# Attention with residual and normalisation, then a gated SiLU MLP

A Trainium2 kernel in raw Bass, and a series of changes to it. Each change is traced through the code, then its result is given.

The kernel first folds the projection weights tile by tile: the tensor engine multiplies `w_raw` by `fold` into PSUM, the scalar engine copies each part into one of two `w_f` slots, and the scalar, vector and Pool engines split it into `w_hi` and `w_lo` with a per-part scale. It then runs `STEPS` attention steps, in which projection, scoring, a maximum-subtracted softmax, value weighting and transposition are spread over the engines at step offsets of up to five. While one batch is processed, the next batch's tokens are transposed and split through `XT_ps`, by `transpose_xn`, `keep_xn` and `low_xn`. Later blocks apply the output projection with residual and normalisation, and a gated MLP over `NBLK` weight blocks. Inside a block, order between engines comes from explicit semaphores, most of whose expected counts are computed from tile and step numbers.

## The inputs

The reference program's inputs, by name, type and shape:

~~~text
x: float32 [16, 128, 1024]
ctx_4096: float32 [16, 128, 1024]
L0_xattn_Wq: float32 [1024, 1024]
L0_xattn_bq: float32 [1024]
L0_xattn_Wk: float32 [1024, 1024]
L0_xattn_bk: float32 [1024]
L0_xattn_Wv: float32 [1024, 1024]
L0_xattn_bv: float32 [1024]
L0_xattn_interference: float32 [16, 4, 4]
L0_xattn_amp: float32 [1]
L0_xattn_Wo: float32 [1024, 1024]
L0_xattn_bo: float32 [1024]
L0_ffn_gate_wq: int32 [3584, 1024]
L0_ffn_gate_scale: float32 [3584]
L0_ffn_up_wq: int32 [3584, 1024]
L0_ffn_up_scale: float32 [3584]
L0_ffn_down_wq: int32 [1024, 3584]
L0_ffn_down_scale: float32 [1024]
~~~

## The kernel

This version passes the check below. Parts that the changes do not touch are left out, as marked.

~~~python
from contextlib import ExitStack
import concourse.bass as bass
from concourse import mybir
F32 = mybir.dt.float32
F32R = mybir.dt.float32r
F16 = mybir.dt.float16
BF16 = mybir.dt.bfloat16
I32 = mybir.dt.int32
ALU = mybir.AluOpType
ACT = mybir.ActivationFunctionType
AX = mybir.AxisListType.X
P = 128
NB = 16
D = 1024
KT = D // P
HEADS, STATES, DK = 16, 4, 16
PAIRS = P // DK
HT = P // (STATES * DK)
VP = 3 * DK + 1
VS = VP + 1
STEPS = NB * KT
SCALE = DK ** -0.5
E_SHIFT = 9.704060527839234
EPS = 1e-5
HID = 3584
FT = HID // P
FB = 2
NBLK = FT // FB
CH = 512
NCH = NB * P // CH
TPC = CH // P
XS = 256.0
TOP = 2.0 ** 13
def until(eng, sem, value):
    if not isinstance(value, int) or value > 0:
        eng.wait_ge(sem, value)
def apart(eng, passed):
    eng.sem_inc(passed, 1)
def program(nc, x, ctx_t, wqkv, b_qk, b_v, mix_rows, amp, wo_t, b_o, gate_w, gate_s, up_w, up_s,
            down_w, down_s, ident_c, pair_mask_c, fold_mask_c, state_eye_c, out):
    ot_scratch = nc.dram_tensor("ot_scratch", (NB, P, KT, P), F32, kind="Internal").ap()
    x1_scratch = nc.dram_tensor("x1_scratch", (NB, P, D), F32, kind="Internal").ap()
    with ExitStack() as ctx:
        def sb(name, shape, dt, scope=ctx):
            return scope.enter_context(nc.sbuf_tensor(name, shape, dt))
        def sem(name):
            return ctx.enter_context(nc.semaphore(name))
        banks = [ctx.enter_context(nc.psum_tensor(f"banks{i}", [P, 2, 512], F32)) for i in range(4)]
# ... lines 49 to 145 left out
        d_scope.close()
        act_passed, dve_passed, pool_passed = sem("act_passed"), sem("dve_passed"), sem("pool_passed")
        pe_passed = sem("pe_passed")
        const_loaded = sem("const_loaded")
        w_loaded = [sem(f"w_loaded{i}") for i in range(6)]
        amp_ready, mix_ready, fold_ready = sem("amp_ready"), sem("mix_ready"), sem("fold_ready")
        bv_wide_ready = sem("bv_wide_ready")
        bias_made, bias_ready = sem("bias_made"), sem("bias_ready")
        w_folded, w_bank_free = sem("w_folded"), sem("w_bank_free")
        w_max_ready, w_all_max_ready = sem("w_max_ready"), sem("w_all_max_ready")
        w_chain, w_hi_ready, v_scaled = sem("w_chain"), sem("w_hi_ready"), sem("v_scaled")
        w_lo_ready, wv_lo_ready = sem("w_lo_ready"), sem("wv_lo_ready")
        q_inv_ready = sem("q_inv_ready")
        ctx_max_ready, ctx_all_max_ready = sem("ctx_max_ready"), sem("ctx_all_max_ready")
# ... lines 160 to 163 left out
        stats_ready, moments_ready = sem("stats_ready"), sem("moments_ready")
        var_ready, rstd_ready, xn_ready = sem("var_ready"), sem("rstd_ready"), sem("xn_ready")
        xn_transposed, xn_hi_ready, xn_lo_ready = sem("xn_transposed"), sem("xn_hi_ready"), sem("xn_lo_ready")
        projected = sem("projected")
# ... lines 168 to 191 left out
        x1_loaded, y_ready, y_stored = [sem("x1_loaded0"), sem("x1_loaded1")], sem("y_ready"), sem("y_stored")
        S_ps, T_ps, QKV_ps = banks[0], banks[1], banks[2]
        PV_ps = banks[3][:, 0, :]
        XT_ps = banks[3][:, 1, 0:P]
        OT_ps = banks[3][:, 1, P:2 * P]
        real = lambda r: not (isinstance(r, int) and r < 0)
        X0_ps = QKV_ps[:].rearrange("p b n -> p (b n)")
        S_flat = S_ps[:].rearrange("p b n -> p (b n)")
        T_flat = T_ps[:].rearrange("p b n -> p (b n)")
        S_pairs = S_flat.rearrange("p (c k) -> p c k", c=PAIRS)
        T_pairs = T_flat.rearrange("p (c k) -> p c k", c=PAIRS)
        PV_pairs = PV_ps[:, 0:PAIRS * VP].rearrange("p (c n) -> p c n", n=VP)
        def pairs_of_tiles(eng, steps):
            steps(0)
            with eng.Fori(1, KT // 2) as i:
                steps(i * 2)
        w_f_tiles = w_f[:].rearrange("p g m (k f) -> p g m k f", f=P)
        w_inv_flat = w_inv[:].rearrange("p j m -> p (j m)")
        def at3(j):
            return slice(3 * j, 3 * j + 3) if isinstance(j, int) else bass.ds(3 * j, 3)
        def at(j):
            return slice(j * P, j * P + P) if isinstance(j, int) else bass.ds(j * P, P)
        ab_scope = ExitStack()
        block = ab_scope.enter_context(nc.Block())
        @block.sync
        def _(sp):
            small = [(ident[:], ident_c), (pair_mask[:], pair_mask_c), (fold_mask[:], fold_mask_c),
                     (state_eye[:], state_eye_c), (mix[:], mix_rows), (bqk_raw[:], b_qk), (bv_raw[:], b_v),
                     (amp_sb[:], amp.partition_broadcast(P))]
            for dst, src in small:
                sp.dma_start(dst, src).then_inc(const_loaded, 16)
            for c in range(3):
                sp.dma_start(w_raw[:, c], wqkv[c]).then_inc(w_loaded[c], 16)
            sp.dma_start(xn[:, 0], x[0]).then_inc(x_loaded[0], 16)
            for c in range(3, 6):
                sp.dma_start(w_raw[:, c], wqkv[c]).then_inc(w_loaded[c], 16)
            sp.dma_start(ctx_raw[:], ctx_t[0]).then_inc(ctx_loaded, 16)
            sp.dma_start(xn[:, 1], x[1]).then_inc(x_loaded[1], 16)
            with sp.Fori(1, KT // 2) as g:
                for c in range(6):
                    sp.wait_ge(w_folded, 6 * g + c - 5)
                    sp.dma_start(w_raw[:, c], wqkv[6 * g + c]).then_inc(w_loaded[c], 16)
            sp.wait_ge(ctx_lo_ready, 1)
            sp.dma_start(ctx_raw[:], ctx_t[1]).then_inc(ctx_loaded, 16)
            def steps(base, batch, ts):
                for t in ts:
                    b, j = batch + t // KT, t % KT
                    if j == 0 and t < 16 and not (isinstance(b, int) and b + 2 >= NB):
                        sp.wait_ge(xn_transposed, KT * b + KT)
                        sp.dma_start(xn[:, t // KT], x[b + 2]).then_inc(x_loaded[t // KT], 16)
                    if j == 5 and t < 16 and not (isinstance(b, int) and b + 2 >= NB):
                        sp.wait_ge(ctx_lo_ready, b + 2)
                        sp.dma_start(ctx_raw[:], ctx_t[b + 2]).then_inc(ctx_loaded, 16)
                    if isinstance(b, int) and t == 8 and b == NB - 1:
                        for c in range(4):
                            sp.dma_start(wo_raw[:, c], wo_t[c]).then_inc(wo_loaded[c], 16)
                        for n in range(2):
                            sp.dma_start(ot_in[:, n], ot_scratch[n].rearrange("p k t -> p (k t)"))\
                              .then_inc(ot_loaded[n], 16)
                    r, w = base + t - 5, (t - 5) % 2
                    if isinstance(r, int) and r < 0:
                        continue
                    rb, rj = batch + (t - 5) // KT, (t - 5) % KT
                    sp.wait_ge(o_t_kept, r + 1)
                    sp.dma_start(ot_scratch[rb, :, rj, :], o_t[:, w]).then_inc(o_t_stored[w], 16)
            steps(0, 0, range(16))
            with sp.Fori(1, NB // 2 - 1) as i:
                steps(i * 16, i * 2, range(16))
            steps(STEPS - 16, NB - 2, range(16))
# ... lines 261 to 264 left out
        def _(pool):
            pool.memset(minus_half[:], -0.5).then_inc(half_ready, 1)
            pool.wait_ge(half_ready, 1)
            def root(n):
                pool.wait_ge(var_ready, n + 1)
                pool.tensor_tensor(rstd[:], var_eps[:], minus_half[:], ALU.pow).then_inc(rstd_ready, 1)
            def ctx_maximum(n):
                pool.wait_ge(ctx_max_ready, n + 1)
                apart(pool, pool_passed)
                pool.partition_all_reduce(ctx_all_max[:], ctx_max[:], P, bass.bass_isa.ReduceOp.max)\
                    .then_inc(ctx_all_max_ready, 1)
            root(0)
            root(1)
            ctx_maximum(0)
            def tiles(j0):
                for g in range(2):
                    j = j0 + g
                    pool.wait_ge(w_max_ready, j + 1)
                    until(pool, w_chain, 6 * j)
                    apart(pool, pool_passed)
                    pool.partition_all_reduce(w_all_max[:], w_part_max[:, g], P, bass.bass_isa.ReduceOp.max)\
                        .then_inc(w_all_max_ready, 1)
                    if real(j - 1):
                        low_v(j - 1, 1 - g)
            def low_v(j, g):
                pool.wait_ge(v_scaled, j + 1)
                apart(pool, pool_passed)
                pool.tensor_tensor(w_lo[:, 2, :, at(j)], w_f_tiles[:, g, 2], w_hi[:, 2, :, at(j)], ALU.subtract)\
                    .then_inc(wv_lo_ready, 1)
            pairs_of_tiles(pool, tiles)
            low_v(KT - 1, 1)
            pool.wait_ge(w_folded, 3 * KT)
            pool.wait_ge(wv_lo_ready, KT)
            pool.wait_ge(w_lo_ready, 2 * KT)
            pool.wait_ge(bias_made, 1)
            pool.memset(v_parts[:, :, :, VP - 1:VP], 1.0).then_inc(ones_ready, 1)
            def steps(base, batch, ts):
                for t in ts:
                    s, b, j = base + t, batch + t // KT, t % KT
                    if t < 16:
                        pool.wait_ge(qk_lo_ready, s + 1)
                        until(pool, scored, s - 1)
                        pool.tensor_tensor(k_wide_lo[:, t % 2],
                                           qk_lo[:, t % 2, 1].bitcast(F32).unsqueeze(1).to_broadcast([P, PAIRS, P]),
                                           pair_mask[:].unsqueeze(2).to_broadcast([P, PAIRS, P]), ALU.mult)\
                            .then_inc(k_wide_lo_ready, 1)
                        pool.wait_ge(v_kept, s + 1)
                        until(pool, attended, s - 3)
                        part = [v_parts[:, t % 4, :, DK * q:DK * (q + 1)] for q in range(3)]
                        whole = v_f[:, t % 2].rearrange("p (c d) -> p c d", d=DK)
                        apart(pool, pool_passed)
                        rest = v_rest[:, t % 2].rearrange("p (c d) -> p c d", d=DK)
                        pool.tensor_copy(part[0], whole).then_inc(v_chain, 1)
                        pool.wait_ge(v_chain, 3 * s + 1)
                        pool.tensor_tensor(rest, whole, part[0], ALU.subtract).then_inc(v_chain, 1)
                        pool.wait_ge(v_chain, 3 * s + 2)
                        apart(pool, pool_passed)
                        pool.tensor_copy(part[1], rest).then_inc(v_chain, 1)
                        pool.wait_ge(v_chain, 3 * s + 3)
                        pool.tensor_tensor(part[2], rest, part[1], ALU.subtract).then_inc(v_split, 1)
                    r = s - 2
                    if not (isinstance(r, int) and r < 0) and t < 18:
                        pool.wait_ge(e_ready, r + 1)
                        pool.wait_ge(e_hi_ready, r + 1)
                        until(pool, attended, r - 1)
                        pool.tensor_tensor(e_lo[:, t % 2], e_f[:, t % 2], e_hi[:, t % 2],
                                           ALU.subtract).then_inc(e_lo_ready, 1)
                    if j == 1 and t < 16 and not (isinstance(b, int) and b + 1 >= NB):
                        ctx_maximum(b + 1)
                    if j == 5 and t < 16 and not (isinstance(b, int) and b + 2 >= NB):
                        root(b + 2)
            steps(0, 0, range(16))
            with pool.Fori(1, NB // 2 - 1) as i:
                steps(i * 16, i * 2, range(16))
            steps(STEPS - 16, NB - 2, range(18))
        @block.scalar
        def _(act):
            act.sem_inc(w_bank_free, 2)
            def tiles(j0):
                for g in range(2):
                    j = j0 + g
                    for m in range(3):
                        n = 3 * j + m
                        act.wait_ge(w_folded, n + 1)
                        until(act, w_lo_ready, 2 * (j - 1))
                        until(act, wv_lo_ready, j - 1)
                        act.activation(w_f_tiles[:, g, m], (S_pairs, T_pairs)[(3 * g + m) % 2], ACT.Copy)\
                           .then_inc(w_bank_free, 1)
                    if real(j - 1):
                        highs(j - 1, 1 - g)
            def highs(j, g):
                act.wait_ge(w_chain, 6 * j + 6)
                apart(act, act_passed)
                for m in range(3):
                    act.activation(w_hi[:, m, :, at(j)], w_f_tiles[:, g, m], ACT.Copy, scale=w_scale[:, g, m:m + 1])\
                       .then_inc(w_hi_ready, 1)
                act.wait_ge(w_hi_ready, 3 * j + 3)
                act.activation(w_f[:, g, 2], w_f[:, g, 2], ACT.Copy, scale=w_scale[:, g, 2:3]).then_inc(v_scaled, 1)
            def keep_xn(n, slot, j, before):
                act.wait_ge(xn_transposed, n + 1)
                if j == 0:
                    until(act, projected, before)
                act.activation(xn_hi[:, slot, j], XT_ps, ACT.Copy).then_inc(xn_hi_ready, 1)
            def keep_ctx(n, slot, before):
                act.wait_ge(ctx_chain, 6 * n + 5)
                until(act, projected, before)
                act.activation(ctx_hi[:, slot], ctx_raw[:], ACT.Copy, scale=ctx_scale[:, 0:1])\
                   .then_inc(ctx_hi_ready, 1)
            tiles(0)
            act.wait_ge(xn_transposed, KT)
            act.activation(xn_hi[:, 0].rearrange("p k t -> p (k t)"), X0_ps, ACT.Copy).then_inc(xn_hi_ready, KT)
            keep_ctx(0, 0, 0)
            with act.Fori(1, KT // 2) as i:
                tiles(i * 2)
            highs(KT - 1, 1)
            act.wait_ge(ctx_chain, 6)
            act.wait_ge(w_lo_ready, 2 * KT)
            act.wait_ge(wv_lo_ready, KT)
            act.wait_ge(q_inv_ready, 1)
            act.wait_ge(bias_ready, 2)
            def steps(base, batch, ts):
                for t in ts:
                    s, b, j = base + t, batch + t // KT, t % KT
                    r = s - 5
                    if not (isinstance(r, int) and r < 0):
                        w = (t - 5) % 2
                        act.wait_ge(o_transposed, r + 1)
                        until(act, o_t_stored[w], 8 * (r - w))
                        act.activation(o_t[:, w], OT_ps, ACT.Copy).then_inc(o_t_kept, 1)
                    if t < 16:
                        act.wait_ge(projected, s + 1)
                        until(act, qk_lo_ready, s - 1)
                        act.activation(qk_f[:, t % 2, 0], QKV_ps[:, t % 2, 0:P], ACT.Identity, scale=q_inv[:, j:j + 1],
                                       bias=bias_qk[:, j, 0:1]).then_inc(qk_kept, 1)
                        act.activation(qk_f[:, t % 2, 1], QKV_ps[:, t % 2, P:2 * P], ACT.Identity,
                                       scale=kv_inv[:, t // KT, j, 0:1], bias=bias_qk[:, j, 1:2]).then_inc(qk_kept, 1)
                        act.wait_ge(qk_kept, 2 * s + 2)
                        until(act, scored, s - 1)
                        act.activation(qk_hi[:, t % 2], qk_f[:, t % 2], ACT.Copy).then_inc(qk_hi_ready, 1)
                        if not (isinstance(b, int) and b + 1 >= NB):
                            keep_xn(s + KT, (t // KT + 1) % 2, j, KT * b)
                            if j == 3:
                                keep_ctx(b + 1, (t // KT + 1) % 2, KT * b)
                    r = s - 2
                    if not (isinstance(r, int) and r < 0) and t < 18:
                        act.wait_ge(s_transposed, r + 1)
                        until(act, attended, r - 1)
                        act.activation(e_hi[:, t % 2], T_pairs, ACT.Exp, bias=E_SHIFT, scale=SCALE)\
                           .then_inc(e_hi_ready, 1)
                        until(act, e_lo_ready, r - 1)
                        act.activation(e_f[:, t % 2], T_pairs, ACT.Exp, bias=E_SHIFT, scale=SCALE)\
                           .then_inc(e_ready, 1)
            steps(0, 0, range(16))
            with act.Fori(1, NB // 2 - 1) as i:
                steps(i * 16, i * 2, range(16))
            steps(STEPS - 16, NB - 2, range(21))
        @block.vector
        def _(dve):
# ... lines 423 to 436 left out
            dve.tensor_tensor(bv_wide[:], bv_raw[:].unsqueeze(2).to_broadcast([P, KT, P]),
                              ident[:, 0:1].unsqueeze(1).to_broadcast([P, KT, P]), ALU.bypass)\
               .then_inc(bv_wide_ready, 1)
            def moments_of(n, slot):
                if isinstance(n, int):
                    dve.wait_ge(x_loaded[slot], 16 * (n // 2 + 1))
                else:
                    dve.wait_ge(x_loaded[slot], 8 * (n - slot + 2))
                for q in range(2):
                    dve.bn_stats(stats[:, q], xn[:, slot, q * 512:(q + 1) * 512]).then_inc(stats_ready, 1)
                dve.wait_ge(stats_ready, 2 * n + 2)
                apart(dve, dve_passed)
                dve.bn_aggr(moments[:], stats[:].rearrange("p a b -> p (a b)")).then_inc(moments_ready, 1)
                dve.wait_ge(moments_ready, n + 1)
                until(dve, rstd_ready, n)
                dve.tensor_scalar(var_eps[:], moments[:, 1:2], EPS, XS ** -2, ALU.add, ALU.mult)\
                   .then_inc(var_ready, 1)
            def normalise(n, slot):
                dve.wait_ge(rstd_ready, n + 1)
                dve.tensor_scalar(xn[:, slot], xn[:, slot], moments[:, 0:1], rstd[:, 0:1],
                                  ALU.subtract, ALU.mult).then_inc(xn_ready, 1)
            def power_of_two(largest, scale, inv, chain, n):
                wide = largest.shape[-1]
                dve.tensor_scalar(binade[:, 0, 0:wide].bitcast(I32), largest.bitcast(I32), 0x7f800000, None,
# ... lines 461 to 464 left out
                dve.wait_ge(chain, 6 * n + 2)
                dve.reciprocal(scale, binade[:, 1, 0:wide]).then_inc(chain, 1)
                dve.wait_ge(chain, 6 * n + 3)
                if not isinstance(n, int):
                    apart(dve, dve_passed)
                dve.tensor_scalar(inv, binade[:, 1, 0:wide], 1 / TOP, None, ALU.mult).then_inc(chain, 1)
                dve.tensor_scalar(scale, scale, TOP, None, ALU.mult).then_inc(chain, 1)
                dve.wait_ge(chain, 6 * n + 5)
            def ctx_maximum(n):
                dve.wait_ge(ctx_loaded, 16 * (n + 1))
                until(dve, ctx_all_max_ready, n)
                dve.tensor_reduce(ctx_max[:], ctx_raw[:].rearrange("p k t -> p (k t)"), AX, ALU.max,
                                  apply_absolute_value=True).then_inc(ctx_max_ready, 1)
# ... lines 478 to 484 left out
            def ctx_low(n, slot):
                dve.wait_ge(ctx_hi_ready, n + 1)
                dve.scalar_tensor_tensor(out=ctx_lo[:, slot], in0=ctx_raw[:], scalar=ctx_scale[:, 0:1],
                                         in1=ctx_hi[:, slot], op0=ALU.mult, op1=ALU.subtract).then_inc(ctx_lo_ready, 1)
            def low_xn(n, slot, j):
                dve.wait_ge(xn_hi_ready, n + 1)
                dve.tensor_tensor(xn_lo[:, slot, j], XT_ps, xn_hi[:, slot, j], ALU.subtract).then_inc(xn_lo_ready, 1)
            def tiles(j0):
                for g in range(2):
                    j = j0 + g
                    dve.wait_ge(w_bank_free, 3 * j + 5)
                    dve.tensor_reduce(w_part_max[:, g], w_f[:, g], AX, ALU.max, apply_absolute_value=True)\
                       .then_inc(w_max_ready, 1)
                    if real(j - 1):
                        lows(j - 1, 1 - g)
                    dve.wait_ge(w_all_max_ready, j + 1)
                    power_of_two(w_all_max[:], w_scale[:, g], w_inv_now[:], w_chain, j)
                    apart(dve, dve_passed)
                    dve.tensor_copy(w_inv_flat[:, at3(j)], w_inv_now[:]).then_inc(w_chain, 1)
            def lows(j, g):
                dve.wait_ge(w_hi_ready, 3 * j + 3)
                apart(dve, dve_passed)
                for m in range(2):
                    dve.scalar_tensor_tensor(out=w_lo[:, m, :, at(j)], in0=w_f_tiles[:, g, m],
                                             scalar=w_scale[:, g, m:m + 1], in1=w_hi[:, m, :, at(j)],
                                             op0=ALU.mult, op1=ALU.subtract).then_inc(w_lo_ready, 1)
            for n in range(2):
                moments_of(n, n)
                normalise(n, n)
                dve.wait_ge(xn_ready, n + 1)
                if n == 0:
                    ctx_maximum(0)
            dve.wait_ge(bias_made, 1)
            dve.tensor_copy(bias_qk[:], QKV_ps[:, 0, 0:2 * KT].rearrange("p (j m) -> p j m", m=2))\
               .then_inc(bias_ready, 1)
            dve.tensor_copy(bias_v[:], banks[3][:].rearrange("p b n -> p (b n)")).then_inc(bias_ready, 1)
            dve.wait_ge(bias_ready, 2)
            tiles(0)
            ctx_scaling(0)
            dve.wait_ge(xn_hi_ready, KT)
            dve.tensor_tensor(xn_lo[:, 0].rearrange("p k t -> p (k t)"), X0_ps,
                              xn_hi[:, 0].rearrange("p k t -> p (k t)"), ALU.subtract).then_inc(xn_lo_ready, KT)
            ctx_low(0, 0)
            with dve.Fori(1, KT // 2) as i:
                tiles(i * 2)
            dve.wait_ge(w_chain, 6 * KT)
            dve.tensor_scalar(q_inv[:], w_inv[:, :, 0], 1 / XS, None, ALU.mult).then_inc(q_inv_ready, 1)
            kv_unscaling(0)
            lows(KT - 1, 1)
            dve.wait_ge(w_lo_ready, 2 * KT)
            dve.wait_ge(wv_lo_ready, KT)
            def steps(base, batch, ts):
                for t in ts:
                    s, b, j = base + t, batch + t // KT, t % KT
                    if t < 16:
                        dve.wait_ge(qk_kept, 2 * s + 2)
                        until(dve, v_split, s - 1)
                        dve.scalar_tensor_tensor(out=v_f[:, t % 2], in0=QKV_ps[:, t % 2, 2 * P:3 * P],
                                                 scalar=kv_inv[:, t // KT, j, 1:2], in1=bias_v[:, j * P:(j + 1) * P],
                                                 op0=ALU.mult, op1=ALU.add).then_inc(v_kept, 1)
                        dve.wait_ge(qk_hi_ready, s + 1)
                        until(dve, scored, s - 1)
                        dve.tensor_tensor(qk_lo[:, t % 2], qk_f[:, t % 2], qk_hi[:, t % 2].bitcast(F32), ALU.subtract)\
                           .then_inc(qk_lo_ready, 1)
                        dve.tensor_tensor(k_wide_hi[:, t % 2],
                                          qk_hi[:, t % 2, 1].bitcast(F32).unsqueeze(1).to_broadcast([P, PAIRS, P]),
                                          pair_mask[:].unsqueeze(2).to_broadcast([P, PAIRS, P]), ALU.mult)\
                           .then_inc(k_wide_hi_ready, 1)
                        if not (isinstance(b, int) and b + 1 >= NB):
                            low_xn(s + KT, (t // KT + 1) % 2, j)
                            if j == 1:
                                ctx_maximum(b + 1)
                            if j == 2:
                                ctx_scaling(b + 1)
                                kv_unscaling((t // KT + 1) % 2)
                            if j == 4:
                                ctx_low(b + 1, (t // KT + 1) % 2)
                    r = s - 1
                    if not (isinstance(r, int) and r < 0) and t < 17:
                        dve.wait_ge(scored, r + 1)
                        until(dve, sm_ready, r - 1)
                        dve.tensor_reduce(neg_max[:, (t - 1) % 2], S_pairs, AX, ALU.max, negate=True)\
                           .then_inc(max_ready, 1)
                        dve.wait_ge(max_ready, r + 1)
                        until(dve, s_transposed, r - 1)
                        dve.tensor_tensor(s_m[:, (t - 1) % 2], S_pairs,
                                          neg_max[:, (t - 1) % 2].unsqueeze(2).to_broadcast([P, PAIRS, P]),
                                          ALU.add).then_inc(sm_ready, 1)
                    r = s - 3
                    if not (isinstance(r, int) and r < 0) and t < 19:
                        w = (t - 3) % 2
                        dve.wait_ge(attended, r + 1)
                        until(dve, o_ready, r - 1)
                        dve.tensor_reduce(o_sum[:, w], PV_pairs[:, :, 0:3 * DK].rearrange("p c (q d) -> p c d q", q=3),
                                          AX, ALU.add).then_inc(o_summed, 1)
                        dve.reciprocal(r_den[:, w], PV_pairs[:, :, VP - 1:VP]).then_inc(den_ready, 1)
                        dve.wait_ge(o_summed, r + 1)
                        dve.wait_ge(den_ready, r + 1)
                        until(dve, o_transposed, r - 1)
                        dve.tensor_tensor(o_tok[:, w].rearrange("p (c d) -> p c d", d=DK), o_sum[:, w],
                                          r_den[:, w].to_broadcast([P, PAIRS, DK]), ALU.mult).then_inc(o_ready, 1)
                    if t < 16 and not (isinstance(b, int) and b + 2 >= NB):
                        if j == 3:
                            moments_of(b + 2, t // KT)
                        if j == 6:
                            normalise(b + 2, t // KT)
            steps(0, 0, range(16))
            with dve.Fori(1, NB // 2 - 1) as i:
                steps(i * 16, i * 2, range(16))
            steps(STEPS - 16, NB - 2, range(19))
        @block.tensor
        def _(pe):
            pe.wait_ge(const_loaded, 16 * 8)
            pe.wait_ge(fold_ready, KT * HT)
            for j in range(KT):
                pe.matmul(QKV_ps[:, 0, 2 * j:2 * j + 2], fold[:, at(j)], bqk_raw[:, j, :], start=True, stop=True)
            pe.wait_ge(bv_wide_ready, 1)
            for j in range(KT):
                mm = pe.matmul(banks[3][:, j // 4, (j % 4) * P:(j % 4 + 1) * P], bv_wide[:, j, :], fold[:, at(j)],
                               start=True, stop=True)
            mm.then_inc(bias_made, 1)
            def tiles(j0):
                for c in range(6):
                    j, n = j0 + c // 3, 3 * j0 + c
                    pe.wait_ge(w_loaded[c], 8 * j0 + 16)
                    pe.wait_ge(w_bank_free, n + 1)
                    apart(pe, pe_passed)
                    for k in range(KT):
                        mm = pe.matmul((S_pairs, T_pairs)[c % 2][:, k, :], w_raw[:, c, k * P:(k + 1) * P],
                                       fold[:, at(j)], start=True, stop=True)
                    mm.then_inc(w_folded, 1)
            tiles(0)
            pe.wait_ge(xn_ready, 1)
            pe.wait_ge(bias_ready, 2)
            for k in range(KT):
                mm = pe.transpose(X0_ps[:, at(k)], xn[:, 0, at(k)], ident[:])
            mm.then_inc(xn_transposed, KT)
            with pe.Fori(1, KT // 2) as i:
                tiles(i * 2)
            def transpose_xn(n, slot, j):
                until(pe, xn_lo_ready, n)
                until(pe, o_t_kept, n - KT - 4)
                pe.transpose(XT_ps, xn[:, slot, j * P:(j + 1) * P], ident[:]).then_inc(xn_transposed, 1)
            def steps(base, batch, ts):
                for t in ts:
                    s, b, j = base + t, batch + t // KT, t % KT
                    here = t // KT % 2
                    r = s - 5
                    if not (isinstance(r, int) and r < 0):
                        pe.wait_ge(o_ready, r + 1)
                        until(pe, o_t_kept, r)
                        if not (isinstance(r, int) and s + KT > STEPS):
                            pe.wait_ge(xn_lo_ready, s + KT)
                        pe.transpose(OT_ps, o_tok[:, (t - 5) % 2], ident[:]).then_inc(o_transposed, 1)
                    if t < 16:
# ... lines 640 to 642 left out
                        if isinstance(b, int) and b == 0:
                            pe.wait_ge(w_lo_ready, 2 * (j + 1))
                            pe.wait_ge(wv_lo_ready, j + 1)
                        cols = slice(j * P, (j + 1) * P)
                        until(pe, v_kept, s - 1)
# ... lines 648 to 656 left out
                        if not (isinstance(b, int) and b + 1 >= NB):
                            if j == 0:
                                pe.wait_ge(xn_ready, b + 2)
                            transpose_xn(s + KT, 1 - here, j)
                    r = s - 1
# ... lines 662 to 702 left out
        xl_b = xl[:].rearrange("p k (b t) -> p k b t", t=P)
        def pairs_of_batches(eng, steps, tail):
            steps(0, range(2))
            with eng.Fori(1, NB // 2) as i:
# ... lines 707 to 714 left out
            def steps(base, ts):
                for t in ts:
                    b, q = base + t, t % 2
                    if t < 2:
                        if not isinstance(b, int):
                            sp.wait_ge(ot_lo_ready, b - 1)
                            sp.dma_start(ot_in[:, q], ot_scratch[b].rearrange("p k t -> p (k t)"))\
                              .then_inc(ot_loaded[q], 16)
                        until(sp, x1_ready, b - 1)
                        sp.dma_start(x_again[:, q], x[b]).then_inc(xa_loaded[q], 16)
                    if real(b - 2):
                        sp.wait_ge(x1_ready, b - 1)
                        sp.dma_start(x1_scratch[b - 2], x1[:, q]).then_inc(x1_stored[q], 16)
# ... lines 728 to 745 left out
            def steps(base, ts):
                for t in ts:
                    b, q = base + t, t % 2
                    if t < 2:
                        pool.wait_ge(xa_loaded[q], 8 * (b - q) + 16)
                        pool.tensor_tensor(x_again[:, q], x_again[:, q], bo_rows[:], ALU.add).then_inc(xb_ready, 1)
                    if real(b - 1):
                        pool.wait_ge(c_var_ready, b)
                        pool.tensor_tensor(c_rstd[:], c_var[:], c_half[:], ALU.pow).then_inc(c_rstd_ready, 1)
            pairs_of_batches(pool, steps, 1)
        @block.scalar
        def _(act):
            def split_wo():
                for j in range(KT):
                    act.wait_ge(wo_loaded[j % 4], 16 * (j // 4 + 1))
                    act.activation(wo_hi[:, j], wo_raw[:, j % 4], ACT.Copy).then_inc(wo_hi_ready, 1)
            def steps(base, ts):
                for t in ts:
                    b, q = base + t, t % 2
                    if t < 2:
                        act.wait_ge(ot_loaded[q], 8 * (b - q) + 16)
                        until(act, o_projected, b - 1)
                        act.activation(ot_hi[:, q], ot_in[:, q], ACT.Copy).then_inc(ot_hi_ready, 1)
                        if isinstance(b, int) and b == 0:
                            split_wo()
                    if real(b - 2):
                        act.wait_ge(xn2_transposed, b - 1)
                        apart(act, act_passed)
                        act.activation(xh_b[:, :, b - 2, :], X2_ps, ACT.Copy).then_inc(xh_ready, 1)
            pairs_of_batches(act, steps, 0)
            for c in range(4):
# ... lines 777 to 823 left out
            def steps(base, ts):
                for t in ts:
                    b, q = base + t, t % 2
                    if t < 2:
                        pe.wait_ge(ot_lo_ready, b + 1)
                        until(pe, x1_ready, b - 1)
                        for j in range(KT):
                            if isinstance(b, int) and b == 0:
                                pe.wait_ge(wo_lo_ready, j + 1)
                            for part, weights in ((ot_hi, (wo_hi, wo_lo)), (ot_lo, (wo_hi,))):
                                for w in weights:
                                    for h in range(2):
                                        mm = pe.matmul(O_ps[q][:, h * 512:(h + 1) * 512],
                                                       part[:, q, j * P:(j + 1) * P], w[:, j, h * 512:(h + 1) * 512],
                                                       start=(j == 0 and part is ot_hi and w is wo_hi),
                                                       stop=(j == KT - 1 and part is ot_lo))
                        mm.then_inc(o_projected, 1)
                    if real(b - 1):
                        pe.wait_ge(xn2_ready, b)
                        until(pe, xl_ready, b - 1)
                        for k in range(KT):
                            mm = pe.transpose(X2_ps[:, k], xn2[:, 0, k * P:(k + 1) * P], ident[:])
                        mm.then_inc(xn2_transposed, 1)
# ... lines 847 to 852 left out
        UPC = FB
        DPC = 2 * TPC
        SPB = NCH
        LAST = NBLK - 2
        def column(table, n):
            return table[:, n:n + 1] if isinstance(n, int) else table[:, bass.ds(n, 1)]
        def pairs_of_blocks(eng, steps):
            steps(0, 0)
            with eng.Fori(1, NBLK // 2 - 1) as i:
# ... lines 862 to 875 left out
            def steps(base, block0):
                for n in range(2):
                    nxt = block0 + n + 1
                    if isinstance(nxt, int) and nxt >= NBLK:
                        continue
                    for c in range(4):
                        load_gu(nxt * 4 + c, c // 2, nxt * 2 + c % 2, c % 2)
                        if c % 2:
                            load_d(nxt * 2 + c // 2, nxt * 2 + c // 2, c // 2)
# ... lines 885 to 895 left out
        def _(pool):
            def steps(base, block0):
                for t in range(2 * SPB):
                    r = base + t
                    for f in range(FB):
                        u = r * UPC + f
                        pool.wait_ge(h_hi_ready, u + 1)
                        until(pool, downed, (r - 1) * DPC)
                        pool.tensor_tensor(h_lo[:, t % 2, f], h_f[:, f % 2], h_hi[:, t % 2, f].bitcast(F32),
                                           ALU.subtract).then_inc(h_lo_ready, 1)
                    if isinstance(r, int) and r > LAST * SPB + SPB:
                        scale(t - SPB - 1)
                if isinstance(base, int) and base > 0:
                    scale(SPB - 1)
            def scale(c):
                for v in range(DPC):
                    tile, h = c * TPC + v // 2, slice(v % 2 * 512, v % 2 * 512 + 512)
# ... lines 913 to 917 left out
        def _(act):
            def convert(a, c, buf, before):
                act.wait_ge(gu_loaded[c % 2], 8 * (a - c % 2) + 16)
                until(act, upped, before)
                act.activation(gu_w[buf][:, c // 2, c % 2].rearrange("p k f -> p (k f)"), gu_raw[:, c % 2],
                               ACT.Copy).then_inc(gu_ready, 1)
            act.wait_ge(scales_ready, 2)
            def steps(base, block0):
                for t in range(2 * SPB):
                    r, n, c = base + t, block0 + t // SPB, t % SPB
                    for f in range(FB):
                        u = r * UPC + f
                        act.wait_ge(gated, u + 1)
                        until(act, h_ready, u - 1)
                        apart(act, act_passed)
                        act.activation(silu[:, f % 2], G_ps[:, f % 2], ACT.Silu,
                                       scale=column(g_sx, n * FB + f)).then_inc(silu_ready, 1)
                        act.wait_ge(h_ready, u + 1)
                        until(act, downed, (r - 1) * DPC)
                        act.activation(h_hi[:, t % 2, f], h_f[:, f % 2], ACT.Copy).then_inc(h_hi_ready, 1)
                    if not (isinstance(n, int) and n + 1 >= NBLK):
                        convert((n + 1) * 4 + c, c, (t // SPB + 1) % 2, n * SPB * UPC)
# ... lines 940 to 971 left out
            def steps(base, block0):
                for t in range(2 * SPB):
                    r, n, c = base + t, block0 + t // SPB, t % SPB
                    for f in range(FB):
                        u = r * UPC + f
                        dve.wait_ge(upped, u + 1)
                        dve.wait_ge(silu_ready, u + 1)
                        until(dve, h_lo_ready, u - 1)
                        dve.scalar_tensor_tensor(out=h_f[:, f % 2], in0=U_ps[:, f % 2], scalar=column(u_sx, n * FB + f),
                                                 in1=silu[:, f % 2], op0=ALU.mult, op1=ALU.mult).then_inc(h_ready, 1)
                    if real(r - 1):
                        add(r - 1, (t - 1) % SPB)
                    if c % 2 and not (isinstance(n, int) and n + 1 >= NBLK):
                        convert((n + 1) * 2 + c // 2, c // 2, (t // SPB + 1) % 2, n * SPB * DPC)
                if isinstance(base, int) and base > 0:
                    add(base + 2 * SPB - 1, SPB - 1)
# ... lines 988 to 1000 left out
            def steps(base, block0):
                for t in range(2 * SPB):
                    r, n, c, buf = base + t, block0 + t // SPB, t % SPB, t // SPB
                    if c == 0:
                        pe.wait_ge(gu_ready, n * 4 + 4)
                    tokens = slice(c * CH, (c + 1) * CH)
                    for f in range(FB):
                        u = r * UPC + f
                        for kind, (bank, done, free) in enumerate(((G_ps, gated, silu_ready), (U_ps, upped, h_ready))):
                            until(pe, free, u - 1)
                            for k in range(KT):
                                for part in (xh, xl):
                                    mm = pe.matmul(bank[:, f % 2], gu_w[buf][:, kind, f, k], part[:, k, tokens],
                                                   start=(k == 0 and part is xh), stop=(k == KT - 1 and part is xl))
                            mm.then_inc(done, 1)
                    if real(r - 1):
                        if c == 1:
                            pe.wait_ge(d_ready, n * 2 + 2)
                        down(r - 1, (c - 1) % SPB, (t - 1) // SPB % 2, (t - 1) % 2)
                if isinstance(base, int) and base > 0:
                    down(base + 2 * SPB - 1, SPB - 1, 1, 1)
            pairs_of_blocks(pe, steps)
        d_block.close()
def kernel(**inputs):
# ... lines 1025 to 1028 left out
    def tiled(w):
        return w.reshape(-1, P, w.shape[1])
# ... lines 1031 to 1057 left out
    handles = {n: nc.dram_tensor(n, v.shape, mybir.dt.from_np(v.dtype), kind="ExternalInput").ap()
               for n, v in arrays.items()}
    out = nc.dram_tensor("out", (NB, P, D), F32, kind="ExternalOutput").ap()
# ... lines 1061 to 1064 left out
~~~

## The check

Each version is built for the chip and then run in the instruction-level simulator with its race detector on. The run must end, and the outputs must be finite and agree with the reference within bounds. A version can fail by a data race (a PSUM bank conflict among them), a semaphore race, a deadlock, NaN or inf, wrong values, a read of memory that it has not written, or a refusal by the build. The simulator fills memory that was never written with NaN and refuses most reads of bytes that still belong to an earlier tile.

## Change 1, to the kernel above

~~~diff
--- before.py
+++ after.py
@@ -347,7 +347,8 @@
                         n = 3 * j + m
                         act.wait_ge(w_folded, n + 1)
                         until(act, w_lo_ready, 2 * (j - 1))
-                        until(act, wv_lo_ready, j - 1)
+                        if m == 2:
+                            until(act, wv_lo_ready, j - 1)
                         act.activation(w_f_tiles[:, g, m], (S_pairs, T_pairs)[(3 * g + m) % 2], ACT.Copy)\
                            .then_inc(w_bank_free, 1)
                     if real(j - 1):
@@ -355,11 +356,13 @@
             def highs(j, g):
                 act.wait_ge(w_chain, 6 * j + 6)
                 apart(act, act_passed)
-                for m in range(3):
+                for m in (2, 0, 1):
                     act.activation(w_hi[:, m, :, at(j)], w_f_tiles[:, g, m], ACT.Copy, scale=w_scale[:, g, m:m + 1])\
                        .then_inc(w_hi_ready, 1)
-                act.wait_ge(w_hi_ready, 3 * j + 3)
-                act.activation(w_f[:, g, 2], w_f[:, g, 2], ACT.Copy, scale=w_scale[:, g, 2:3]).then_inc(v_scaled, 1)
+                    if m == 2:
+                        act.wait_ge(w_hi_ready, 3 * j + 1)
+                        act.activation(w_f[:, g, 2], w_f[:, g, 2], ACT.Copy, scale=w_scale[:, g, 2:3])\
+                           .then_inc(v_scaled, 1)
             def keep_xn(n, slot, j, before):
                 act.wait_ge(xn_transposed, n + 1)
                 if j == 0:
@@ -398,11 +401,12 @@
                                        bias=bias_qk[:, j, 0:1]).then_inc(qk_kept, 1)
                         act.activation(qk_f[:, t % 2, 1], QKV_ps[:, t % 2, P:2 * P], ACT.Identity,
                                        scale=kv_inv[:, t // KT, j, 0:1], bias=bias_qk[:, j, 1:2]).then_inc(qk_kept, 1)
+                        if not (isinstance(b, int) and b + 1 >= NB):
+                            keep_xn(s + KT, (t // KT + 1) % 2, j, KT * b)
                         act.wait_ge(qk_kept, 2 * s + 2)
                         until(act, scored, s - 1)
                         act.activation(qk_hi[:, t % 2], qk_f[:, t % 2], ACT.Copy).then_inc(qk_hi_ready, 1)
                         if not (isinstance(b, int) and b + 1 >= NB):
-                            keep_xn(s + KT, (t // KT + 1) % 2, j, KT * b)
                             if j == 3:
                                 keep_ctx(b + 1, (t // KT + 1) % 2, KT * b)
                     r = s - 2
@@ -542,6 +546,8 @@
                         dve.scalar_tensor_tensor(out=v_f[:, t % 2], in0=QKV_ps[:, t % 2, 2 * P:3 * P],
                                                  scalar=kv_inv[:, t // KT, j, 1:2], in1=bias_v[:, j * P:(j + 1) * P],
                                                  op0=ALU.mult, op1=ALU.add).then_inc(v_kept, 1)
+                        if not (isinstance(b, int) and b + 1 >= NB):
+                            low_xn(s + KT, (t // KT + 1) % 2, j)
                         dve.wait_ge(qk_hi_ready, s + 1)
                         until(dve, scored, s - 1)
                         dve.tensor_tensor(qk_lo[:, t % 2], qk_f[:, t % 2], qk_hi[:, t % 2].bitcast(F32), ALU.subtract)\
@@ -551,7 +557,6 @@
                                           pair_mask[:].unsqueeze(2).to_broadcast([P, PAIRS, P]), ALU.mult)\
                            .then_inc(k_wide_hi_ready, 1)
                         if not (isinstance(b, int) and b + 1 >= NB):
-                            low_xn(s + KT, (t // KT + 1) % 2, j)
                             if j == 1:
                                 ctx_maximum(b + 1)
                             if j == 2:
~~~

The change narrows the scalar engine's `wv_lo_ready` wait to `m == 2`, makes `highs` convert and rescale part 2 first, and moves `keep_xn` and `low_xn` earlier in each step. Two things are to be checked: whether every use of the old `w_f[:, g, 2]` ends before it is overwritten, and whether the moved `keep_xn` and `low_xn` form no wait cycle with `transpose_xn`.

`w_f[:, g]` has two slots, so tile `j`'s copies replace tile `j - 2`. Parts 0 and 1 are read by `tensor_reduce`, `highs` and `lows`; `low_v` on Pool reads only part 2. The copies of parts 0 and 1 keep `until(act, w_lo_ready, 2 * (j - 1))`, and part 2 also keeps `wv_lo_ready` at `j - 1`. In `highs`, `w_chain` at `6 * j + 6` comes after the tile's maximum, so `tensor_reduce` has finished. Earlier tiles leave `w_hi_ready` at `3 * j` and part 2's conversion adds one, so `3 * j + 1` proves that its read ended before the in-place rescale. `lows` still waits for all three.

In step `s`, `transpose_xn` waits for `xn_lo_ready` at `s + KT`, supplied by `low_xn` of step `s - 1` (for step 0, by the subtraction from `X0_ps`), and for `o_t_kept` at `s - 4`, supplied at the head of the scalar engine's step `s`. It stands ahead of the tensor engine's `r = s - 1` part. `keep_xn` follows it, and `low_xn` follows `keep_xn` through `xn_hi_ready`. Each link leads to earlier work, so no circle closes.

Verdict: it passes the check.

Result: the version passed the check.

## Change 2, on top of change 1

~~~diff
--- before.py
+++ after.py
@@ -201,10 +201,6 @@
         S_pairs = S_flat.rearrange("p (c k) -> p c k", c=PAIRS)
         T_pairs = T_flat.rearrange("p (c k) -> p c k", c=PAIRS)
         PV_pairs = PV_ps[:, 0:PAIRS * VP].rearrange("p (c n) -> p c n", n=VP)
-        def pairs_of_tiles(eng, steps):
-            steps(0)
-            with eng.Fori(1, KT // 2) as i:
-                steps(i * 2)
         w_f_tiles = w_f[:].rearrange("p g m (k f) -> p g m k f", f=P)
         w_inv_flat = w_inv[:].rearrange("p j m -> p (j m)")
         def at3(j):
@@ -274,8 +270,6 @@
                 pool.partition_all_reduce(ctx_all_max[:], ctx_max[:], P, bass.bass_isa.ReduceOp.max)\
                     .then_inc(ctx_all_max_ready, 1)
             root(0)
-            root(1)
-            ctx_maximum(0)
             def tiles(j0):
                 for g in range(2):
                     j = j0 + g
@@ -291,7 +285,11 @@
                 apart(pool, pool_passed)
                 pool.tensor_tensor(w_lo[:, 2, :, at(j)], w_f_tiles[:, g, 2], w_hi[:, 2, :, at(j)], ALU.subtract)\
                     .then_inc(wv_lo_ready, 1)
-            pairs_of_tiles(pool, tiles)
+            tiles(0)
+            ctx_maximum(0)
+            root(1)
+            with pool.Fori(1, KT // 2) as i:
+                tiles(i * 2)
             low_v(KT - 1, 1)
             pool.wait_ge(w_folded, 3 * KT)
             pool.wait_ge(wv_lo_ready, KT)
@@ -346,8 +344,9 @@
                     for m in range(3):
                         n = 3 * j + m
                         act.wait_ge(w_folded, n + 1)
-                        until(act, w_lo_ready, 2 * (j - 1))
-                        if m == 2:
+                        if m < 2:
+                            until(act, w_lo_ready, 2 * (j - 2) + m + 1)
+                        else:
                             until(act, wv_lo_ready, j - 1)
                         act.activation(w_f_tiles[:, g, m], (S_pairs, T_pairs)[(3 * g + m) % 2], ACT.Copy)\
                            .then_inc(w_bank_free, 1)
@@ -499,32 +498,33 @@
                     dve.wait_ge(w_bank_free, 3 * j + 5)
                     dve.tensor_reduce(w_part_max[:, g], w_f[:, g], AX, ALU.max, apply_absolute_value=True)\
                        .then_inc(w_max_ready, 1)
-                    if real(j - 1):
-                        lows(j - 1, 1 - g)
                     dve.wait_ge(w_all_max_ready, j + 1)
                     power_of_two(w_all_max[:], w_scale[:, g], w_inv_now[:], w_chain, j)
                     apart(dve, dve_passed)
                     dve.tensor_copy(w_inv_flat[:, at3(j)], w_inv_now[:]).then_inc(w_chain, 1)
+                    if real(j - 1):
+                        lows(j - 1, 1 - g)
             def lows(j, g):
-                dve.wait_ge(w_hi_ready, 3 * j + 3)
-                apart(dve, dve_passed)
                 for m in range(2):
+                    dve.wait_ge(w_hi_ready, 3 * j + 2 + m)
+                    apart(dve, dve_passed)
                     dve.scalar_tensor_tensor(out=w_lo[:, m, :, at(j)], in0=w_f_tiles[:, g, m],
                                              scalar=w_scale[:, g, m:m + 1], in1=w_hi[:, m, :, at(j)],
                                              op0=ALU.mult, op1=ALU.subtract).then_inc(w_lo_ready, 1)
-            for n in range(2):
-                moments_of(n, n)
-                normalise(n, n)
-                dve.wait_ge(xn_ready, n + 1)
-                if n == 0:
-                    ctx_maximum(0)
+            moments_of(0, 0)
+            normalise(0, 0)
             dve.wait_ge(bias_made, 1)
             dve.tensor_copy(bias_qk[:], QKV_ps[:, 0, 0:2 * KT].rearrange("p (j m) -> p j m", m=2))\
                .then_inc(bias_ready, 1)
             dve.tensor_copy(bias_v[:], banks[3][:].rearrange("p b n -> p (b n)")).then_inc(bias_ready, 1)
             dve.wait_ge(bias_ready, 2)
             tiles(0)
+            ctx_maximum(0)
+            dve.wait_ge(xn_ready, 1)
+            moments_of(1, 1)
             ctx_scaling(0)
+            normalise(1, 1)
+            dve.wait_ge(xn_ready, 2)
             dve.wait_ge(xn_hi_ready, KT)
             dve.tensor_tensor(xn_lo[:, 0].rearrange("p k t -> p (k t)"), X0_ps,
                               xn_hi[:, 0].rearrange("p k t -> p (k t)"), ALU.subtract).then_inc(xn_lo_ready, KT)
~~~

The change moves `lows` after `power_of_two`, splits its `w_hi_ready` wait and the scalar engine's `w_lo_ready` wait by part, and starts `ctx_maximum(0)` and the second token tile's normalisation after `tiles(0)`. Two things are to be checked: whether the per-part counts cover each read and overwrite of `w_hi` and `w_f`, and whether the new order keeps `moments` and `rstd` intact until `normalise(0, 0)` ends, without a wait cycle.

`highs` converts parts 2, 0, 1, raising `w_hi_ready` to `3 * j + 1`, `3 * j + 2` and `3 * j + 3`. `lows` waits for `3 * j + 2 + m`, so each part is read after its own conversion. For tile `j - 2`, `lows` takes `w_lo_ready` to `2 * (j - 2) + 1`, then one more; the copies over parts 0 and 1 wait for exactly `2 * (j - 2) + m + 1`, and part 2 for `wv_lo_ready` at `j - 1`. `w_hi` has its own columns `at(j)` per tile. `power_of_two` writes `w_scale[:, g]`, while the later `lows` reads slot `1 - g`.

`dve.wait_ge(xn_ready, 1)` stands before `moments_of(1, 1)`, so `bn_aggr` replaces `moments` after `normalise(0, 0)`. `root(1)` replaces `rstd` only after `var_ready` 2, raised behind the same wait.

Pool runs `root(0)`, `tiles(0)`, `ctx_maximum(0)`, `root(1)`; the vector engine raises `var_ready` 1, `w_max_ready` 1 and 2, `ctx_max_ready` 1, `var_ready` 2 in that order. Pool's `low_v(0, 0)` needs `v_scaled` 1, which follows `w_chain` 6 from tile 0. The waits are met in sequence.

Verdict: it passes the check.

Result: the version passed the check.

## Change 3, to the kernel above

~~~diff
--- before.py
+++ after.py
@@ -530,9 +530,9 @@
             dve.wait_ge(w_chain, 6 * KT)
             dve.tensor_scalar(q_inv[:], w_inv[:, :, 0], 1 / XS, None, ALU.mult).then_inc(q_inv_ready, 1)
             kv_unscaling(0)
-            lows(KT - 1, 1)
-            dve.wait_ge(w_lo_ready, 2 * KT)
-            dve.wait_ge(wv_lo_ready, KT)
+            lows(KT - 1, (KT - 1) % 3)
+            dve.wait_ge(w_lo_ready, 2 * KT + 2)
+            dve.wait_ge(wv_lo_ready, KT + 1)
             def steps(base, batch, ts):
                 for t in ts:
                     s, b, j = base + t, batch + t // KT, t % KT
@@ -542,6 +542,8 @@
                         dve.scalar_tensor_tensor(out=v_f[:, t % 2], in0=QKV_ps[:, t % 2, 2 * P:3 * P],
                                                  scalar=kv_inv[:, t // KT, j, 1:2], in1=bias_v[:, j * P:(j + 1) * P],
                                                  op0=ALU.mult, op1=ALU.add).then_inc(v_kept, 1)
+                        if not (isinstance(b, int) and b + 1 >= NB):
+                            low_xn(s + KT, (t // KT + 1) % 2, j)
                         dve.wait_ge(qk_hi_ready, s + 1)
                         until(dve, scored, s - 1)
                         dve.tensor_tensor(qk_lo[:, t % 2], qk_f[:, t % 2], qk_hi[:, t % 2].bitcast(F32), ALU.subtract)\
@@ -551,7 +553,6 @@
                                           pair_mask[:].unsqueeze(2).to_broadcast([P, PAIRS, P]), ALU.mult)\
                            .then_inc(k_wide_hi_ready, 1)
                         if not (isinstance(b, int) and b + 1 >= NB):
-                            low_xn(s + KT, (t // KT + 1) % 2, j)
                             if j == 1:
                                 ctx_maximum(b + 1)
                             if j == 2:
~~~

The change computes the slot of the vector engine's last `lows` call modulo 3, raises the two waits after it, and moves `low_xn` ahead of the `qk_hi_ready` wait. Two things are to be checked: whether the increments of `w_lo_ready` and `wv_lo_ready` reach `2 * KT + 2` and `KT + 1`, and whether the moved `low_xn` forms no wait cycle with `keep_xn`.

`lows` adds one to `w_lo_ready` for each `m in range(2)`. In `tiles` it runs for `j - 1` = 0 to 6, and once more after the loop, so eight calls give 16. The new slot `(KT - 1) % 3` is 1, as it was. The wait asks for `2 * KT + 2` = 18. The vector engine therefore never enters `steps`. A second fault stands on the next line: `low_v` runs eight times, while `KT + 1` asks for 9. The first wait is reached first because it comes earlier in the same engine's order.

The moved `low_xn` needs `xn_hi_ready` from `keep_xn` of its own step, and that `keep_xn` needs `low_xn` only of the step before, so this place adds no circle.

The other engines then run dry. Pool waits in step 0 for `qk_lo_ready` 1. The tensor engine transposes token part 8, then in step 1 `transpose_xn` waits for `xn_lo_ready` 9, which step 0's `low_xn` would give. The scalar engine's `keep_xn` of step 1 waits for `xn_transposed` 10. Nothing can move: the kernel deadlocks.

Verdict: it deadlocks.

Result: the version deadlocked.

~~~text
DeadlockException: Deadlock detected!
simulate(): machine quiescent with 9 timeline(s) still parked — deadlock:
  The program has branches, so an instruction said to be still to come may never run.
  Core 0: DVE is stuck at I-2898 (EventSemaphore, just before kernel.py:542): w_lo_ready (Sem124) is 16 and must be >= 18. Everything found on this core that adds to it has run; DVE I-2895 (TensorScalarPtr, kernel.py:508) is the last in program order.
  Core 0: PL is stuck at I-470 (TensorTensor, kernel.py:307): qk_lo_ready (Sem147) is 0 and must be >= 1. DVE I-2903 (TensorTensor, kernel.py:549) would add 1, but comes 3 instructions after I-2898, where DVE is stuck; 47 more instructions would add to it.
[cut]
~~~
